# A change to a kernel

A Trainium2 kernel in raw Bass. Each change is traced through the code before it is run; then its result is given, and at the end why.

## The inputs

From the reference program:

~~~python
kernel_name = 'mk_perceiver_d1_seqx_r8_78c792'
~~~

The reference program's inputs, by name, type and shape:

~~~text
x: float32 [16, 64, 512]
ctx_4096: float32 [16, 128, 512]
L0_xattn_Wq: float32 [4096, 512]
L0_xattn_Wk: float32 [1024, 512]
L0_xattn_Wv: float32 [1024, 512]
L0_xattn_Wd: float32 [512, 4096]
L0_attn_Wq: float32 [512, 512]
L0_attn_bq: float32 [512]
L0_attn_Wk: float32 [512, 512]
L0_attn_bk: float32 [512]
L0_attn_Wv: float32 [512, 512]
L0_attn_bv: float32 [512]
L0_attn_Wo: float32 [512, 512]
L0_attn_bo: float32 [512]
L0_ffn_W_base: float32 [512, 512]
L0_ffn_b_base: float32 [512]
L0_ffn_W_gate: float32 [8, 512]
L0_ffn_W_thr: float32 [1, 512]
L0_ffn_b_thr: float32 [1]
L0_ffn_A: float32 [8, 16, 512]
L0_ffn_B: float32 [8, 512, 16]
~~~

## The kernel

This version passes the check below. Parts that the changes do not touch are left out, as marked.

~~~python
from contextlib import ExitStack
import concourse.bass as bass
from concourse import mybir
F32 = mybir.dt.float32
F32R = mybir.dt.float32r
ALU = mybir.AluOpType
ACT = mybir.ActivationFunctionType
AXX = mybir.AxisListType.X
P = 128
B, S, D = 16, 64, 512
KT = D // P
TOK = B * S
NT = TOK // P
HALF = TOK // 2
HB = B // 2
DH = 128
NKV = 8
# ... lines 18 to 35 left out
K_TILES = [(0, 0), (1, 0), (2, 0), (3, 0), (0, 1), (1, 1), (2, 1), (3, 1),
           (4, 0), (5, 0), (4, 1), (5, 1), (6, 0), (7, 0), (6, 1), (7, 1)]
NKT = len(K_TILES)
# ... lines 39 to 45 stand in the diff
RES = [(0, 0), (1, 1), (1, 0), (0, 1)]
Q0 = NKT
def build(nc, x, ctxT, w_k, w_v, w_q, w_d, w_s, w_o, w_b, w_ag, w_eb, consts, bias_cols, bias_rows, b_thr,
          kscr, vscr, out):
    es = ExitStack()
    with es:
        def sem(name):
            return es.enter_context(nc.semaphore(name))
        def sb(stack, name, shape, dt=F32):
            return stack.enter_context(nc.sbuf_tensor(name, shape, dt))
        X = sb(es, "X", [P, NT, D])
        raw8 = sb(es, "raw8", [P, 8, 256])
        sm4 = [sb(es, f"sm{i}", [P, 512]) for i in range(4)]
# ... lines 59 to 74 left out
        t1 = [sb(es, f"t1{i}", [P, HALF]) for i in range(2)]
        sw = [sb(es, f"sw{i}", [P, HALF]) for i in range(2)]
        xs = ExitStack()
        x7 = sb(xs, "x7", [P, 7, 2, 1024], F32R)
        w7 = [sb(xs, f"w7{i}", [P, 2, 7 * 256], F32R) for i in range(2)]
        qr = sb(xs, "qr", [P, B, REP, S])
        kr = sb(xs, "kr", [P, B, S])
        cq = [sb(xs, f"cq{i}", [P, HALF]) for i in range(2)]
        u2 = sb(xs, "u2", [P, HALF])
        pc = sb(xs, "pc", [P, HALF])
# ... lines 85 to 99 left out
        cT = sb(p1, "cT", [P, KT, TOK])
        cxh = sb(p1, "cxh", [P, KT, TOK], F32R)
        cxl = sb(p1, "cxl", [P, KT, TOK], F32R)
# ... lines 103 to 113 stand in the diff
        piece_src = [w_k[0], w_k[1], w_v[0], w_v[1], w_k[2], w_k[3], w_v[2], w_v[3]]
        raw2 = [raw8[:, 4 * i:4 * i + 4, :].rearrange("p n c -> p (n c)") for i in range(2)]
        ws7 = ExitStack()
# ... lines 117 to 125 left out
        vts = sb(ss, "vts", [P, HALF])
# ... lines 127 to 162 left out
        def pb(name):
            return es.enter_context(nc.psum_tensor(name, [P, 2, 512], F32))
        pj, sc, tp, pv = pb("pj"), pb("sc"), pb("tp"), pb("pv")
# ... lines 166 to 169 left out
        s_ks = [sem(f"s_ks{i}") for i in range(2)]
        s_vs = [sem(f"s_vs{i}") for i in range(2)]
        s_rq = sem("s_rq")
# ... lines 173 to 178 left out
        ln_var, ln_rstd, ln_xn, ln_t = sem("ln_var"), sem("ln_rstd"), sem("ln_xn"), sem("ln_t")
        chi, clo = sem("chi"), sem("clo")
        phi, plo_p, plo_d = sem("phi"), sem("plo_p"), sem("plo_d")
        kproj, vproj, vcp = sem("kproj"), sem("vproj"), sem("vcp")
        ln_cp, tdone, x7hi = sem("ln_cp"), sem("tdone"), sem("x7hi")
        x_done = sem("x_done")
        wsum, whi, wlo = sem("wsum"), sem("whi"), sem("wlo")
        stp, cadd, pcp = sem("stp"), sem("cadd"), sem("pcp")
        t1_done, swp, sin_done, rope = sem("t1_done"), sem("swp"), sem("sin_done"), sem("rope")
        wd_hi, wd_lo = sem("wd_hi"), sem("wd_lo")
        tp_t, tp_c = sem("tp_t"), sem("tp_c")
        scored, masked, maxed, subbed = sem("scored"), sem("masked"), sem("maxed"), sem("subbed")
# ... lines 191 to 194 left out
        ln_hi, ln2_lo, ln3_lo = sem("ln_hi"), sem("ln2_lo"), sem("ln3_lo")
        proj, pj_act = sem("proj"), sem("pj_act")
        zeroed, bq_done = sem("zeroed"), sem("bq_done")
        vt_t, vc_done = sem("vt_t"), sem("vc_done")
# ... lines 199 to 215 left out
        N_SM = 4 * NKV
        N_SS = SCH * NSU
        XD0 = 7
        N_PAIR = 2 * NKV
        k_bank = [pj[:, 0, :], pj[:, 1, :], tp[:, 0, :], tp[:, 1, :]]
        A_BANK, B_BANK, C_BANK, T_BANK = pj[:, 0, :], pj[:, 1, :], tp[:, 1, :], tp[:, 0, :]
# ... lines 222 to 229 left out
        def q_out(p, k):
            r, h = RES[k]
            return qr[:, h * HB:(h + 1) * HB, 2 * p + r, :]
        def bs(ap):
            return ap.rearrange("p (b s) -> p b s", s=S)
# ... lines 235 to 249 left out
            width = late[i][3]
            n = late[i][1].shape[1]
            return raw2[i % 2][:, 0:n * width].rearrange("p (k c) -> p k c", k=n)
# ... lines 253 to 259 stand in the diff
            if n < NT:
                return cq[n % 2][:, :]
            return ((t1[1], sw[1], t1[0], sw[0]), sm4)[n // NT - 1][n % 4][:, :]
        def fin_bank(i):
# ... lines 264 to 271 stand in the diff
            def load_x(i):
                sp.dma_start(X[:, 2 * i:2 * i + 2, :], x[:, 2 * i:2 * i + 2, :]).then_inc(s_x[i], 16)
            def load_ctx(half, i):
                c = slice(half * HALF, (half + 1) * HALF)
                sp.dma_start(cT[:, 2 * i:2 * i + 2, c], ctxT[:, 2 * i:2 * i + 2, c]).then_inc(s_ctx[2 * half + i], 16)
            def load_piece(j):
                sp.dma_start(raw2[j % 2], piece_src[j]).then_inc(s_w[j % 2], 16)
            def spill_k(ki):
                g, h = K_TILES[ki]
                sp.wait_ge(rope, ki + 1)
                sp.dma_start(kscr[g, :, h * HALF:(h + 1) * HALF], kst[ki % 2][:, :]).then_inc(s_ks[ki % 2], 16)
            def spill_v(vi):
                sp.wait_ge(vcp, vi + 1)
                g = 4 * (vi // NT)
                sp.dma_start(vscr[g:g + 4, :, vi % NT, :].rearrange("g p d -> p g d"),
                             vst[vi % 2][:, :].rearrange("p (g d) -> p g d", g=4)).then_inc(s_vs[vi % 2], 16)
            def load_q(n, p, raw=raw8):
                sp.dma_start(raw[:, 0:4, :].rearrange("p n c -> p (n c)"), w_q[n, p]).then_inc(s_rq, 16)
# ... lines 290 to 295 left out
            load_piece(0)
            load_ctx(0, 0)
            load_ctx(0, 1)
            load_piece(1)
# ... lines 300 to 302 left out
            sp.wait_ge(plo_d, 1)
            load_piece(2)
            sp.wait_ge(plo_p, 1)
            load_piece(3)
            for i in range(4):
# ... lines 308 to 317 stand in the diff
                    sp.wait_ge(plo_d, 7)
# ... lines 319 to 334 stand in the diff
                load_d(0, i)
            for i in range(2):
# ... lines 337 to 344 stand in the diff
                    load_q(g + 2, 0)
                sp.wait_ge(scored, 4 * g + 4)
                load_kr(g + 1)
# ... lines 348 to 352 left out
                if not last:
                    sp.wait_ge(wlo, 4 * g + 10)
                    load_q(g + 2, 1)
                sp.wait_ge(pv_t, 4 * g + 4)
                load_vv(g + 1, 1)
            with sp.Fori(0, NKV - 2) as g:
# ... lines 359 to 364 left out
            sp.wait_ge(wlo, 2 * N_PAIR)
# ... lines 366 to 370 left out
            sp.wait_ge(wd_lo, 2 * NKV)
# ... lines 372 to 384 left out
        def _(pool):
# ... lines 386 to 391 left out
            def piece_lo(j):
                pool.wait_ge(phi, j + 1)
                pool.tensor_tensor(pieces[j][:, 1], raw2[j % 2].rearrange("p (k c) -> p k c", k=pieces[j].shape[2]),
                                   pieces[j][:, 0].bitcast(F32), ALU.subtract).then_inc(plo_p, 1)
            def rope_sin(par, n):
                pool.wait_ge(swp, n + 1)
                pool.tensor_tensor(bs(sw[par][:, :]), bs(sw[par][:, :]), rep(cst[:, C_SIN:C_SIN + S], HB),
                                   ALU.mult).then_inc(sin_done, 1)
            def rope_add(par, n, o):
                pool.wait_ge(t1_done, n + 1)
                pool.wait_ge(sin_done, n + 1)
                pool.tensor_tensor(o, bs(t1[par][:, :]), bs(sw[par][:, :]), ALU.add).then_inc(rope, 1)
            def rope_k(ki):
                rope_sin(ki % 2, ki)
# ... lines 406 to 416 stand in the diff
                s3 = bs(sm4[c][:, :])
                pool.tensor_tensor(s3, s3, per_group(mx[:, c, :], 8), ALU.subtract).then_inc(subbed, 1)
            def normalise(n, c):
                pool.wait_ge(recd, n + 1)
                s3 = bs(sm4[c][:, :])
                pool.tensor_tensor(s3, s3, per_group(rz[:, c, :], 8), ALU.mult).then_inc(normed, 1)
            pool.wait_ge(mh_set, 1)
            piece_lo(1)
            pool.wait_ge(s_const, 16)
            for ki in range(NKT):
# ... lines 427 to 434 stand in the diff
                    if i - 1 in FIRST_DVE:
                        pool.wait_ge(rope, Q0 + i)
                    rope_add(i % 2, Q0 + i, q_out(p, k))
            def head(g, n, more, first=False):
# ... lines 439 to 441 left out
                    normalise(4 * g + c, c)
                for c in range(2, 4):
                    subtract_max(4 * g + c, c)
# ... lines 445 to 451 stand in the diff
                        for c in range(2, 4):
                            normalise(4 * g + c, c)
                    if more:
                        w7_lo(2 * n + 2 + p, p)
            head(0, 1, True, True)
            with pool.Fori(1, NKV - 2) as g:
                head(g, g + 1, True)
            head(NKV - 2, NKV - 1, False)
# ... lines 460 to 462 left out
            def split_out(v):
                t, h = UNITS[v]
                pool.wait_ge(o_hi, v + 1)
                pool.tensor_tensor(al[:, t, h * HALF:(h + 1) * HALF], ot[v % 2][:, :],
                                   ah[:, t, h * HALF:(h + 1) * HALF].bitcast(F32),
                                   ALU.subtract).then_inc(o_lo, 1)
            q = 4 * (NKV - 1)
# ... lines 470 to 480 left out
            pool.wait_ge(stp, 7 * N_PAIR)
# ... lines 482 to 484 left out
            pool.wait_ge(outx, 8 * NKV)
# ... lines 486 to 492 left out
            for n in range(N_SS):
# ... lines 494 to 501 left out
                if n in BIAS_AT:
# ... lines 503 to 506 left out
                    pool.tensor_tensor(X[:, i, :], X[:, i, :], brow_o[:, :], ALU.add).then_inc(xbo, 1)
# ... lines 508 to 515 left out
            for i in range(NT):
                pool.wait_ge(ln_xn, 2 * NT + i + 1)
                pool.tensor_tensor(X[:, i, :], X[:, i, :], brow_b[:, :], ALU.add).then_inc(xbo, 1)
        @block.scalar
        def _(act):
# ... lines 521 to 531 left out
            def swap(par, src):
                act.activation(sw[par][0:64, :], src[64:128, :], ACT.Copy)
                act.activation(sw[par][64:128, :], src[0:64, :], ACT.Copy).then_inc(swp, 1)
            def swap_k(ki):
                act.wait_ge(t1_done, ki + 1)
                if ki >= 2:
                    act.wait_ge(rope, ki - 1)
                swap(ki % 2, k_bank[ki % 4])
            def ln_copy(n):
                act.wait_ge(ln_t, n + 1)
                act.activation(cT[:, :, n * P:(n + 1) * P], ln_bank(n).rearrange("p (k t) -> p k t", k=KT),
                               ACT.Copy).then_inc(ln_cp, 1)
            def v_copy(vi):
                act.wait_ge(vproj, vi + 1)
                if vi >= 2:
                    act.wait_ge(s_vs[vi % 2], 16 * (vi // 2))
                act.activation(vst[vi % 2][:, :], pv[:, vi % 2, :], ACT.Copy).then_inc(vcp, 1)
            def block_hi(i):
                if i < 2:
                    act.wait_ge(ln_cp, 4)
                elif i == 2:
                    act.wait_ge(ln_cp, NT)
                else:
                    act.wait_ge(tdone, (1, 3, 2, 4)[i - 3])
# ... lines 556 to 563 stand in the diff
            def part_copy(dst, n, bank):
                act.wait_ge(stp, n)
                act.activation(dst[:, :], bank, ACT.Copy).then_inc(pcp, 1)
            piece_hi(0)
            ctx_hi(0, range(KT))
            piece_hi(1)
            ctx_hi(1, range(KT))
# ... lines 571 to 577 stand in the diff
                        act.wait_ge(kproj, 8)
                        piece_hi(5)
                    elif i in (9, 11):
# ... lines 581 to 584 left out
                    continue
                v_copy(i)
# ... lines 587 to 604 stand in the diff
                else:
                    act.wait_ge(cadd, ready)
# ... lines 607 to 624 stand in the diff
                act.wait_ge(subbed, n + 1)
                act.activation(sm4[c][:, :], sm4[c][:, :], ACT.Exp, scale=scale).then_inc(exped, 1)
            def p_copy(q, c):
                act.wait_ge(tp_t, q + 1)
                act.activation(pt[c % 2][:, :], T_BANK, ACT.Copy).then_inc(tp_c, 1)
# ... lines 630 to 635 left out
            def head(g, n, more, first=False):
                q = 4 * g
                def turn(p, k):
                    j = 3 * p + (0, 1, 0, 2)[k]
                    swap_q(k % 2, ri(2 * n + p, k), k, A_BANK if k == 2 else cq[j % 2], 6 * n + j + 1)
                exp(q, 0, X_SCALE)
                part_copy(pc, 14 * n + 1, A_BANK)
                exp(q + 1, 1, X_SCALE)
                act.wait_ge(stp, 14 * n + 2)
                wdhi(g, 0, wdh)
                turn(0, 0)
                wdhi(g, 1, wdh)
                part_copy(u2, 14 * n + 3, A_BANK)
                exp(q + 2, 2, X_SCALE)
                p_copy(q, 0)
# ... lines 651 to 657 stand in the diff
                turn(0, 2)
                turn(0, 3)
# ... lines 660 to 666 stand in the diff
                    wdhi(g + 1, 1, wd7h)
                turn(1, 0)
# ... lines 669 to 682 stand in the diff
            head(NKV - 2, NKV - 1, False)
            def late_hi(i):
                act.wait_ge(s_l[i % 2], 16 * (i // 2 + 1))
                act.activation(late[i][1], late_raw(i), ACT.Copy).then_inc(lhi, 1)
            def ln_hi_tile(n, also=None):
                i = n % NT
                act.wait_ge(ln_t, n + 1)
                src = ln_bank(n).rearrange("p (k t) -> p k t", k=KT)
                if also is not None:
                    act.activation(also[:, :, i * P:(i + 1) * P], src, ACT.Copy)
                hi(src, xh[:, :, i * P:(i + 1) * P], ln_hi)
            def k_tile(v):
                t, h = UNITS[v]
                act.wait_ge(proj, ST * v + 1)
                src = bs(pj[:, (ST * v) % 2, :])
# ... lines 698 to 709 left out
            def v_tile(v):
                act.wait_ge(proj, ST * v + 3)
                act.activation(vts[:, :], pj[:, (ST * v + 2) % 2, :], ACT.Copy).then_inc(pj_act, 1)
            def pt_copy(n):
                act.wait_ge(pt_t, n + 1)
                act.activation(pts[n % 2][:, :], tp[:, n % 2, :], ACT.Copy).then_inc(pt_done, 1)
# ... lines 716 to 730 left out
            for par in range(2):
                act.activation(bqm[:, par, :], bcol[:, 0, :], ACT.Copy,
                               scale=cst[:, C_PAR + par:C_PAR + par + 1]).then_inc(bq_done, 1)
# ... lines 734 to 783 left out
        def _(dve):
# ... lines 785 to 795 left out
            def ln_eps(grp):
                dve.wait_ge(dve_seq, seq[0])
                c = slice(4 * grp, 4 * grp + 4)
                dve.tensor_scalar(veps[:, c], mv[:, c, 1], EPS, None, ALU.add).then_inc(ln_var, 1)
# ... lines 800 to 810 left out
            def ln_apply(n):
# ... lines 812 to 814 left out
                if n < NT:
                    if n >= 2:
                        dve.wait_ge(ln_t, n - 1)
                elif n == NT:
                    dve.wait_ge(rope, Q0 + 8 * NKV)
                elif n >= NT + 4:
                    dve.wait_ge(ln_t, n - 3)
# ... lines 822 to 825 left out
            def ln_lo(n):
                i = n % NT
                dve.wait_ge(ln_hi, n - NT + 1)
                dve.tensor_tensor(xl[:, :, i * P:(i + 1) * P], ln_bank(n).rearrange("p (k t) -> p k t", k=KT),
                                  xh[:, :, i * P:(i + 1) * P].bitcast(F32),
                                  ALU.subtract).then_inc(ln2_lo if n < 2 * NT else ln3_lo, 1)
# ... lines 832 to 843 left out
            def piece_lo(j):
                dve.wait_ge(phi, j + 1)
                dve.tensor_tensor(pieces[j][:, 1], raw2[j % 2].rearrange("p (k c) -> p k c", k=pieces[j].shape[2]),
                                  pieces[j][:, 0].bitcast(F32), ALU.subtract).then_inc(plo_d, 1)
            def t1_mul(par, n, src):
                dve.wait_ge(rope, n - 1)
                dve.tensor_tensor(bs(t1[par][:, :]), bs(src), rep(cst[:, C_COS:C_COS + S], HB),
                                  ALU.mult).then_inc(t1_done, 1)
            def t1_k(ki):
                dve.wait_ge(kproj, ki + 1)
                if ki >= 2:
                    dve.wait_ge(rope, ki - 1)
                dve.tensor_tensor(bs(t1[ki % 2][:, :]), bs(k_bank[ki % 4]), rep(cst[:, C_COS:C_COS + S], HB),
                                  ALU.mult).then_inc(t1_done, 1)
            def block_lo(i):
                dve.wait_ge(x7hi, i + 1)
                dve.tensor_tensor(x7b(i, 1), x7src[i], x7b(i, 0).bitcast(F32), ALU.subtract).then_inc(x_done, 1)
            def w7_sum(m, raw=raw8):
                dve.wait_ge(s_rq, 16 * (m + 1))
                a21, a11, a12, a22, b1, b2, b3, b4 = (raw[:, i, :] for i in range(8))
                dve.tensor_tensor(b1, a21, a22, ALU.add).then_inc(wsum, 1)
                dve.tensor_tensor(b3, a11, a21, ALU.subtract).then_inc(wsum, 1)
                dve.wait_ge(wsum, 4 * m + 1)
# ... lines 867 to 882 stand in the diff
                dve.wait_ge(pcp, copies)
                dve.wait_ge(swp, was)
                dve.tensor_tensor(cq[par][:, :], bank, copy[:, :], ALU.add).then_inc(cadd, 1)
            piece_lo(0)
            ctx_lo(0, range(KT))
            ctx_lo(1, range(KT))
            piece_lo(2)
            dve.wait_ge(s_const, 16)
            for ki in range(NKT):
# ... lines 892 to 899 stand in the diff
                    ln_apply(n + 1)
            w7_sum(0)
            ln_apply(6)
            ln_apply(7)
            def mix(i):
                b11, b21, b22, b12 = xblock(0, 0), xblock(1, 0), xblock(1, 1), xblock(0, 1)
                o, p, q = ((b11, b12, b11), (b12, b22, b12), (b22, b22, b11), (b21, b21, b22))[i]
# ... lines 907 to 912 stand in the diff
            block_lo(2)
            dve.wait_ge(tdone, 1)
            mix(2)
# ... lines 916 to 949 stand in the diff
            def mask_max(n, c):
                s3 = bs(sm4[c][:, :])
                dve.wait_ge(scored, n + 1)
                dve.tensor_tensor(s3, bs(sc[:, c % 2, :]), mask3, ALU.add).then_inc(masked, 1)
                dve.wait_ge(masked, n + 1)
                dve.tensor_reduce(mx[:, c, :], s3, AXX, ALU.max).then_inc(maxed, 1)
            def mask_max_s(n):
                c = n % 4
                dve.wait_ge(scored, N_SM + n + 1)
                dve.tensor_tensor(sm4[c][:, :].rearrange("p (a n s) -> p a n s", a=2, s=S),
                                  sc[:, :, 0:256].rearrange("p a (n s) -> p a n s", s=S), mask4,
                                  ALU.add).then_inc(masked, 1)
                dve.wait_ge(masked, N_SM + n + 1)
                dve.tensor_reduce(mx[:, c, :], bs(sm4[c][:, :]), AXX, ALU.max).then_inc(maxed, 1)
            def sum_rec(n, c):
                dve.wait_ge(exped, n + 1)
                dve.tensor_reduce(zs[:, c, :], bs(sm4[c][:, :]), AXX, ALU.add).then_inc(summed, 1)
# ... lines 967 to 977 left out
            def out_add(g, j, banks=O_BANK):
                dve.wait_ge(outx, 8 * g + j + 1)
                dve.tensor_tensor(X[:, j, :], X[:, j, :], banks[j], ALU.add).then_inc(x_done, 1)
            def head(g, n, more, first=False):
                q = 4 * g
                def c_mix(p, k):
                    m = 2 * n + p
                    if k == 0:
                        c_add(p, 7 * m + 2, 3 * m + 1, Q0 + 7 if first and p == 0 else ri(m - 1, 1) + 1, C_BANK, pc)
                    elif k == 1:
                        c_add((p + 1) % 2, 7 * m + 5, 3 * m + 3, ri(m - 1, 3) + 1, A_BANK, pc)
                    else:
                        c_add(p, 7 * m + 7, 3 * m + 2, ri(m, 0) + 1, C_BANK, u2)
                def t1_q(p, k):
                    m = 2 * n + p
                    if k == 2:
                        dve.wait_ge(stp, 7 * m + 6)
                        t1_mul(0, ri(m, 2), A_BANK)
                    else:
                        j = (0, 1, 0, 2)[k]
                        dve.wait_ge(cadd, 3 * m + j + 1)
                        t1_mul(k % 2, ri(m, k), cq[(p + j) % 2][:, :])
# ... lines 1000 to 1003 left out
                sum_rec(q + 1, 1)
                t1_q(0, 0)
# ... lines 1006 to 1012 stand in the diff
                c_lo(q, 0)
                wd_split(g, 1, wdh, wdl)
# ... lines 1015 to 1022 left out
                if more:
                    w7_sum(2 * n + 2)
# ... lines 1025 to 1030 left out
                c_mix(1, 1)
                t1_q(1, 1)
                c_lo(q + 2, 2)
# ... lines 1034 to 1039 stand in the diff
                out_add(g, 4)
                if more:
                    out_add(g, 5)
# ... lines 1043 to 1045 left out
            with dve.Fori(1, NKV - 2) as g:
                head(g, g + 1, True)
            head(NKV - 2, NKV - 1, False)
            def out_stats(i):
                dve.wait_ge(x_done, XD0 + 8 * (NKV - 1) + i + 1)
                ln_stats(i)
            q, g = 4 * (NKV - 1), NKV - 1
            dve.wait_ge(stp, 7 * N_PAIR)
# ... lines 1054 to 1101 left out
            def vc_copy(v):
# ... lines 1103 to 1110 left out
                last.then_inc(vc_done, 1)
            def select_out(n):
# ... lines 1113 to 1119 left out
                dve.tensor_scalar(o3, src[:, :, 0, :], cst[:, C_PAR:C_PAR + 1], bcol[:, 2, t:t + 1],
                                  ALU.mult, ALU.add).then_inc(ssel1, 1)
# ... lines 1122 to 1124 left out
                dve.scalar_tensor_tensor(ot[v % 2][:, c * P:(c + 1) * P].rearrange("p (b q) -> p b q", q=S),
                                         src[:, :, 1, :], cst[:, C_PAR + 1:C_PAR + 2], o3,
                                         ALU.mult, ALU.add).then_inc(ssel, 1)
            def out_add_s(i):
                dve.wait_ge(outp, i + 1)
                dve.wait_ge(xbo, i + 1)
                dve.tensor_tensor(X[:, i, :], X[:, i, :], pj[:, i % 2, :], ALU.add).then_inc(sadd, 1)
# ... lines 1132 to 1166 left out
            def hg_copy(i):
                dve.wait_ge(hg_t, i + 1)
                dve.tensor_copy(hg[:, 2 * i:2 * i + 2, :],
                                sc[:, i % 2, 0:2 * (P + NG)].rearrange("p (a c) -> p a c", a=2)).then_inc(hg_c, 1)
# ... lines 1171 to 1183 left out
            dve.tensor_scalar(gt[:, :], hg[:, :, P + NE], bthr[:, 0:1], None, ALU.add).then_inc(gate, 1)
# ... lines 1185 to 1208 left out
            for i in range(NT):
                dve.wait_ge(fin_t, i + 1)
                dve.wait_ge(xbo, NT + i + 1)
                dve.tensor_tensor(X[:, i, :], X[:, i, :], fin_bank(i), ALU.add).then_inc(fin, 1)
        @block.tensor
        def _(pe):
            def ln_tile(n):
# ... lines 1216 to 1218 left out
                last.then_inc(ln_t, 1)
            def k_tile(ki):
# ... lines 1221 to 1226 left out
                elif ki:
                    pe.wait_ge(plo_d, (1, None, 4, 5)[piece])
                if h == 1:
                    pe.wait_ge(clo, 2 * KT)
                if ki >= 4:
                    pe.wait_ge(t1_done, ki - 3)
# ... lines 1233 to 1236 left out
                for n, (k, part) in enumerate(order):
                    if ki == 0:
                        if n == 0:
                            pe.wait_ge(phi, 1)
                        if n == KT:
                            pe.wait_ge(plo_d, 1)
# ... lines 1243 to 1247 left out
                last.then_inc(kproj, 1)
            def v_tile(vi):
                gg, i = vi // NT, vi % NT
                tok = slice(i * P, (i + 1) * P)
                pe.wait_ge(plo_d, 3 + 4 * gg)
                if vi >= 2:
                    pe.wait_ge(vcp, vi - 1)
                for k in range(KT):
                    for part, (a, r) in enumerate(((cxh, 0), (cxh, 1), (cxl, 0))):
                        last = pe.matmul(pv[:, vi % 2, :], a[:, k, tok], wv[gg][:, r, k, :],
                                         start=(k == 0 and part == 0), stop=(k == KT - 1 and part == 2))
                last.then_inc(vproj, 1)
# ... lines 1260 to 1263 left out
            def product(bank, p, w, xb, start, stop):
                for k in range(2):
                    wh, wl = (w7[p][:, i, w * 256 + k * P:w * 256 + (k + 1) * P] for i in range(2))
                    mh, ml = (x7[:, xb, i, k * HALF:(k + 1) * HALF] for i in range(2))
                    for part, (a, r) in enumerate(((wh, mh), (wh, ml), (wl, mh))):
                        last = pe.matmul(bank, a, r, start=(start and k == 0 and part == 0),
                                         stop=(stop and k == 1 and part == 2), skip_group_check=True)
                return last
            pe.wait_ge(warm_set, 1)
            for _ in range(WARM_UP):
                pe.matmul(pv[:, 0, :], x7[:, 0, 0, 0:P], x7[:, 0, 0, P:640], start=True, stop=True)
            for t, i in PHASE1:
                if t == "k":
                    k_tile(i)
                else:
                    v_tile(i)
# ... lines 1280 to 1312 stand in the diff
                if h == 1:
                    pe.wait_ge(masked, 4 * g + j - 1)
                else:
                    pe.wait_ge(x_done, XD0 + 8 * g - 3 + (0 if held else c))
                for b in range(4):
                    bb = 8 * h + 4 * c + b
                    for hp in range(2):
                        blk = (b // 2 * 2 + hp) * 2 + b % 2
                        for r in range(2):
                            last = pe.matmul(sc[64 * r:64 * r + 64, c, blk * S:(blk + 1) * S],
                                             qr[:, bb, 2 * hp + r, :], kr[:, bb, :], start=True, stop=True)
                last.then_inc(scored, 1)
            def p_transposes(g, j):
                pe.wait_ge(normed, 4 * g + j + 1)
                for b in range(4):
                    last = pe.transpose(T_BANK[:, b * P:(b + 1) * P], sm4[j][:, b * P:(b + 1) * P], ident)
                last.then_inc(tp_t, 1)
            def pv_x(g, j):
# ... lines 1331 to 1336 left out
                for bp in range(2):
                    for bo in range(2):
                        rows, cols = slice(64 * bo, 64 * bo + 64), slice(bp * 256, (bp + 1) * 256)
                        last = pe.matmul(pv[:, bo, cols], vv[rows, 4 * h + 2 * c + bp, :], pt[c][rows, cols],
                                         start=True, stop=True)
                last.then_inc(pv_t, 1)
            def out_x(g, j, banks=O_BANK, wh=wdh, wl=wdl):
# ... lines 1344 to 1347 left out
                for r in range(REP):
                    if j == 0 and r % 2 == 0:
                        pe.wait_ge(wd_lo, 2 * g + r // 2 + 1)
                    for part, (a, w) in enumerate(((ch, wh), (cl, wh), (ch, wl))):
# ... lines 1352 to 1354 left out
            def head(g, n, more, first=False):
                def free(m):
                    pe.wait_ge(t1_done, ri(m - 1, 2) + 1)
                    pe.wait_ge(swp, ri(m - 1, 2) + 1)
# ... lines 1359 to 1370 stand in the diff
                product(C_BANK, 0, W_12, X_21, True, True).then_inc(stp, 1)
                if first:
                    pe.wait_ge(rope, ri(m, 0))
                scores_x(g, 2)
                scores_x(g, 3)
                pe.wait_ge(cadd, 3 * m + 1)
                product(A_BANK, 0, W_S2, X_T2, False, False).then_inc(stp, 1)
                p_transposes(g, 0)
                product(C_BANK, 0, W_S1, X_T1, True, False).then_inc(stp, 1)
                pe.wait_ge(pcp, 3 * m + 2)
                product(A_BANK, 0, W_S3, X_T3, False, False).then_inc(stp, 1)
                pv_x(g, 0)
                pe.wait_ge(cadd, 3 * m + 2)
                product(A_BANK, 0, W_22, X_T4, False, True).then_inc(stp, 1)
                p_transposes(g, 1)
                product(C_BANK, 0, W_S4, X_22, False, True).then_inc(stp, 1)
# ... lines 1387 to 1390 left out
                pe.wait_ge(wlo, 2 * m + 2)
                free(m)
                product(A_BANK, 1, W_11, X_11, True, False).then_inc(stp, 1)
                pe.wait_ge(masked, 4 * g + 3)
                out_x(g, 1)
                pe.wait_ge(cadd, 3 * m)
                product(C_BANK, 1, W_12, X_21, True, True).then_inc(stp, 1)
                pe.wait_ge(masked, 4 * g + 4)
                out_x(g, 2)
                pe.wait_ge(cadd, 3 * m + 1)
                product(A_BANK, 1, W_S2, X_T2, False, False).then_inc(stp, 1)
# ... lines 1402 to 1404 left out
                product(C_BANK, 1, W_S1, X_T1, True, False).then_inc(stp, 1)
                pe.wait_ge(pcp, 3 * m + 2)
                product(A_BANK, 1, W_S3, X_T3, False, False).then_inc(stp, 1)
                pv_x(g, 2)
                pe.wait_ge(cadd, 3 * m + 2)
                product(A_BANK, 1, W_22, X_T4, False, True).then_inc(stp, 1)
                p_transposes(g, 3)
                product(C_BANK, 1, W_S4, X_22, False, True).then_inc(stp, 1)
# ... lines 1413 to 1415 left out
                if more:
# ... lines 1417 to 1420 left out
                    pe.wait_ge(cadd, 3 * m + 3)
# ... lines 1422 to 1426 left out
            def proj_s(v, tile, first=0, end=3 * KT):
# ... lines 1428 to 1433 left out
                for m in range(first, end):
                    i, part = m // 3, m % 3
                    if k == 0:
                        i, part = (m // 2, m % 2 * 2) if m < 2 * KT else (m - 2 * KT, 1)
                        if m == 2 * KT:
                            pe.wait_ge(ln2_lo, 4)
# ... lines 1440 to 1443 left out
            def proj_s_free(k, t, h, tile):
                if k == 0:
                    pe.wait_ge(ln_hi, 4)
                    pe.wait_ge(x_done, XD0 + 8 * NKV - 3)
                elif k == 1:
                    pe.wait_ge(x_done, XD0 + 8 * NKV - 1)
                elif k == 2 * ST:
                    pe.wait_ge(ln2_lo, NT)
# ... lines 1452 to 1455 left out
            def proj_s_share(v, c):
                tiles = ([(v + 1, 2)] if 0 < v < NSU - 1 else []) + ([(v + 2, 0), (v + 2, 1)] if v + 2 < NSU else [])
                cuts = {3: (0, 9, 18, 27, 36), 2: (0, 0, 8, 16, 24), 1: (0, 6, 12, 12, 12), 0: (0,) * 5}[len(tiles)]
                for i, (n, tile) in enumerate(tiles):
                    first, end = (min(max(cuts[c + j] - 3 * KT * i, 0), 3 * KT) for j in range(2))
# ... lines 1461 to 1469 left out
            def scores_s(n):
# ... lines 1471 to 1474 left out
                pe.wait_ge(masked, N_SM + n)
# ... lines 1476 to 1483 left out
            def p_transposes_s(n):
                pe.wait_ge(normed, N_SM + n + 1)
                if n == 0:
                    pe.wait_ge(vc_done, 1)
                elif n % SCH == 0:
                    pe.wait_ge(vc_done, n // SCH + 1)
                if n >= 2:
                    pe.wait_ge(pt_done, n - 1)
                for i in range(4):
                    last = pe.transpose(tp[:, n % 2, i * P:(i + 1) * P], sm4[n % 4][:, i * P:(i + 1) * P], ident)
                last.then_inc(pt_t, 1)
            def pv_s(n):
# ... lines 1496 to 1500 left out
                for b in range(2):
                    for t in range(2):
                        last = pe.matmul(pv[64 * t:64 * t + 64, n % 2, b * P:(b + 1) * P],
# ... lines 1504 to 1506 left out
            def ln2(i):
                if i < 2:
                    pe.wait_ge(masked, N_SM - 1 + i)
                elif i < 4:
                    pe.wait_ge(pv_lo, N_SM)
# ... lines 1512 to 1520 stand in the diff
            g = NKV - 1
            last7 = (O7_BANK, wd7h, wd7l)
            pe.wait_ge(rope, Q0 + 8 * NKV)
            pe.wait_ge(s_kr, 16 * NKV)
# ... lines 1525 to 1535 left out
            pe.wait_ge(cadd, 3 * N_PAIR)
# ... lines 1537 to 1574 left out
            def ln3(i):
                if i == 0:
                    pe.wait_ge(masked, N_SM + N_SS)
# ... lines 1578 to 1580 left out
            def out_s(i, first=0, end=3 * KT):
# ... lines 1582 to 1584 left out
                for m in range(first, end):
# ... lines 1586 to 1594 left out
            def out_s_free(i):
# ... lines 1596 to 1601 left out
                    pe.wait_ge(pj_act, ST * NSU - 1 + i)
                else:
# ... lines 1604 to 1613 stand in the diff
                    m = OUT_SHARE * (n - OUT_AT)
                    out_s(m // (3 * KT), m % (3 * KT), m % (3 * KT) + OUT_SHARE)
# ... lines 1616 to 1618 left out
            def hidden(i):
# ... lines 1620 to 1626 left out
                o = sc[:, i // 2 % 2, (i % 2) * (P + NG):(i % 2 + 1) * (P + NG)]
# ... lines 1628 to 1750 left out
~~~

## The check

Each version is built for the chip and then run in the instruction-level simulator with its race detector on. The run must end, and the outputs must be finite and agree with the reference within bounds. A version can fail by a data race, a semaphore race, a deadlock, NaN or inf, wrong values, a read of memory that it has not written, or a refusal by the build. The simulator fills memory that was never written with NaN and refuses most reads of bytes that still belong to an earlier tile.

## Change 1, to the kernel above

~~~diff
--- before.py
+++ after.py
@@ -39,7 +39,7 @@
 NVT = 2 * NT
 PHASE1 = [("k", i) for i in range(6)] + [(t, i) for v in range(5) for t, i in
                                          (("v", v), ("k", 6 + 2 * v), ("k", 7 + 2 * v))] + \
-         [("v", i) for i in range(5, NVT)]
+         [("v", i) for i in range(5, 12)]
 LN_AT = 3
 W_11, W_12, W_22, W_S1, W_S2, W_S3, W_S4 = range(7)
 X_11, X_21, X_22, X_T1, X_T2, X_T3, X_T4 = range(7)
@@ -103,11 +103,10 @@
         p1.close()
         wv = [wv0, wv1]
         f2 = ExitStack()
-        sb(f2, "gap_f2", [P, 120 * 256])
+        sb(f2, "gap_f2", [P, 100 * 256])
         raw8b = sb(f2, "raw8b", [P, 8, 256])
-        u2b = sb(f2, "u2b", [P, HALF])
-        pcb = sb(f2, "pcb", [P, HALF])
         f2.close()
+        pcb, u2b = sm4[0], sm4[1]
         kst, vst = sm4[0:2], sm4[2:4]
         pieces = [wk[0][:, :, :, :], wk[1][:, :, :, :], wv0[:, :, 0:2, :], wv0[:, :, 2:4, :],
                   wk[0][:, :, :, :], wk[1][:, :, :, :], wv1[:, :, 0:2, :], wv1[:, :, 2:4, :]]
@@ -253,7 +252,7 @@
         def ln_bank(n):
             if n < NT:
                 return sc[:, n % 2, :]
-            t, b = (((sc, 0), (sc, 1), (pv, 0), (pv, 1)), ((pv, 0), (pv, 1), (sc, 1), (tp, 1)),
+            t, b = (((sc, 0), (sc, 1), (pv, 0), (pv, 1)), ((pv, 0), (pv, 1), (tp, 1), (tp, 0)),
                     ((sc, 0), (sc, 1), (tp, 0), (tp, 1)), ((tp, 0), (tp, 1), (tp, 0), (tp, 1)))[n // 4 - 2][n % 4]
             return t[:, b, :]
         def ln_tmp(n):
@@ -264,8 +263,8 @@
             return (pj, pv, tp)[i // 2 % 3][:, i % 2, :]
         def ri(m, k):
             return Q0 + 4 * m + k
-        FIRST = [(0, 0), (1, 0), (0, 2), (1, 2), (0, 1), (1, 1), (0, 3), (1, 3)]
-        FIRST_DVE = (5, 7)
+        FIRST = [(0, 0), (1, 0), (0, 1), (0, 2), (1, 2), (1, 1), (0, 3), (1, 3)]
+        FIRST_DVE = (3, 5, 7)
         block = es.enter_context(nc.Block())
         @block.sync
         def _(sp):
@@ -308,10 +307,13 @@
                 load_x(i)
             sp.dma_start(bcol[:, :, :], bias_cols).then_inc(s_cols, 16)
             sp.dma_start(bthr[:, :], b_thr).then_inc(s_cols, 16)
+            for j in (4, 5):
+                sp.wait_ge(plo_d, j - 2)
+                load_piece(j)
             for ki in range(NKT):
                 spill_k(ki)
-                if ki in (1, 2, 6, 8):
-                    j = {1: 4, 2: 5, 6: 6, 8: 7}[ki]
+                if ki in (6, 8):
+                    j = {6: 6, 8: 7}[ki]
                     sp.wait_ge(plo_d, j - 2)
                     load_piece(j)
                 if ki == 12:
@@ -319,16 +321,17 @@
                     load_q(0, 0)
                 if ki % 2 and ki >= 5:
                     spill_v((ki - 5) // 2)
+            sp.wait_ge(ln_t, NT)
+            load_q(0, 1, raw8b)
             for vi in range(6, NVT):
                 spill_v(vi)
-                if vi == 8:
+                if vi == 7:
                     sp.wait_ge(wlo, 2)
-                    load_q(0, 1)
-                elif vi == 13:
-                    sp.wait_ge(wlo, 4)
-                    load_q(1, 1)
+                    sp.wait_ge(wsum, 8)
+                    load_q(1, 0)
             for i in range(2):
                 sp.wait_ge(s_ks[i], 16 * NKT // 2)
+            sp.wait_ge(wlo, 4)
             load_kr(0)
             sp.wait_ge(vproj, NVT)
             for i in range(2):
@@ -337,8 +340,8 @@
                 sp.wait_ge(s_vs[i], 16 * NVT // 2)
             for i in range(2):
                 load_vv(0, i)
-            sp.wait_ge(x_done, XD0)
-            load_q(1, 0, raw8b)
+            sp.wait_ge(wlo, 6)
+            load_q(1, 1)
             def head(g, last):
                 if not last:
                     sp.wait_ge(wlo, 4 * g + 8)
@@ -406,11 +409,11 @@
                 if ki >= 2:
                     pool.wait_ge(s_ks[ki % 2], 16 * (ki // 2))
                 rope_add(ki % 2, ki, bs(kst[ki % 2][:, :]))
-            def w7_lo(m, p):
+            def w7_lo(m, p, raw=raw8):
                 pool.wait_ge(whi, m + 1)
                 for i in range(2):
                     c = slice(i * 896, (i + 1) * 896)
-                    pool.tensor_tensor(w7[p][:, 1, c], raw8[:, 1:8, :].rearrange("p n c -> p (n c)")[:, c],
+                    pool.tensor_tensor(w7[p][:, 1, c], raw[:, 1:8, :].rearrange("p n c -> p (n c)")[:, c],
                                        w7[p][:, 0, c].bitcast(F32), ALU.subtract).then_inc(wlo, 1)
             def subtract_max(n, c):
                 pool.wait_ge(maxed, n + 1)
@@ -427,8 +430,8 @@
                 rope_k(ki)
                 if ki in (5, 7):
                     ln_pow((ki - 5) // 2)
-            for m in range(2):
-                w7_lo(m, m % 2)
+            w7_lo(0, 0, raw8)
+            w7_lo(1, 1, raw8b)
             for i, (p, k) in enumerate(FIRST):
                 rope_sin(i % 2, Q0 + i)
                 if i not in FIRST_DVE:
@@ -445,7 +448,8 @@
                 for p in range(2):
                     for k in range(4):
                         rope_sin(k % 2, ri(2 * n + p, k))
-                        rope_add(k % 2, ri(2 * n + p, k), q_out(p, k))
+                        if more or p == 0 or k < 2:
+                            rope_add(k % 2, ri(2 * n + p, k), q_out(p, k))
                         if first and p == 0 and k == 0:
                             w7_lo(3, 1)
                     if p == 0:
@@ -556,8 +560,8 @@
                 if i == 5:
                     act.wait_ge(vproj, NVT)
                 hi(x7src[i], x7b(i, 0), x7hi)
-            def w7_hi(m, p, free, raw=raw8):
-                act.wait_ge(wsum, 4 * m + 4 if raw is raw8 else 16)
+            def w7_hi(m, p, raw, free):
+                act.wait_ge(wsum, 4 * m + 4)
                 if free is not None:
                     act.wait_ge(stp, free)
                 hi(raw[:, 1:8, :].rearrange("p n c -> p (n c)"), w7[p][:, 0, :], whi)
@@ -571,7 +575,7 @@
             piece_hi(2)
             for t, i in PHASE1:
                 if t == "k":
-                    if i == 6:
+                    if i == 4:
                         act.wait_ge(kproj, 6)
                         piece_hi(4)
                     elif i == 8:
@@ -587,18 +591,17 @@
                 if LN_AT <= i < LN_AT + 4:
                     ln_copy(2 * (i - LN_AT))
                     ln_copy(2 * (i - LN_AT) + 1)
-                if i in (5, 6):
-                    block_hi(i - 5)
-                elif i == 7:
+                if i == 5:
+                    block_hi(0)
+                    act.wait_ge(kproj, NKT)
+                    w7_hi(0, 0, raw8, None)
+                elif i == 6:
+                    block_hi(1)
+                elif i == 8:
+                    w7_hi(1, 1, raw8b, None)
                     block_hi(2)
-                    act.wait_ge(kproj, NKT)
-                    w7_hi(0, 0, None)
-                elif i in (9, 11):
-                    block_hi((i - 3) // 2)
                 elif i == 10:
-                    w7_hi(1, 1, None)
-            block_hi(5)
-            block_hi(6)
+                    block_hi(3)
             def swap_q(par, n, k, src, ready):
                 if k == 2:
                     act.wait_ge(t1_done, n + 1)
@@ -607,18 +610,27 @@
                 act.wait_ge(rope, n - 1)
                 swap(par, src)
             part_copy(pc, 1, A_BANK)
+            for i in range(2):
+                act.wait_ge(s_ks[i], 16 * NKT // 2)
             part_copy(pcb, 3, B_BANK)
             swap_q(0, Q0, 0, cq[0], 1)
+            v_copy(12)
+            swap_q(1, Q0 + 1, 0, cq[1], 2)
+            block_hi(4)
+            v_copy(13)
             part_copy(u2, 5, A_BANK)
-            swap_q(1, Q0 + 1, 0, cq[1], 2)
             part_copy(u2b, 6, B_BANK)
-            part_copy(pc, 7, A_BANK)
-            part_copy(pcb, 8, B_BANK)
-            swap_q(0, Q0 + 2, 2, A_BANK, None)
-            swap_q(1, Q0 + 3, 2, B_BANK, None)
-            swap_q(0, Q0 + 4, 1, cq[0], 3)
+            v_copy(14)
+            v_copy(15)
+            block_hi(5)
+            block_hi(6)
+            part_copy(pc, 7, C_BANK)
+            part_copy(pcb, 8, T_BANK)
+            swap_q(0, Q0 + 2, 1, cq[0], 3)
+            swap_q(1, Q0 + 3, 2, A_BANK, None)
+            swap_q(0, Q0 + 4, 2, B_BANK, None)
+            w7_hi(2, 0, raw8, 13)
             swap_q(1, Q0 + 5, 1, cq[1], 4)
-            w7_hi(2, 0, 13, raw8b)
             swap_q(0, Q0 + 6, 3, cq[0], 5)
             swap_q(1, Q0 + 7, 3, cq[1], 6)
             def exp(n, c, scale):
@@ -651,7 +663,7 @@
                 part_copy(pc, 14 * n + 4, C_BANK)
                 exp(q + 3, 3, X_SCALE)
                 if first:
-                    w7_hi(3, 1, 14)
+                    w7_hi(3, 1, raw8, 14)
                 c_hi(q, 0)
                 turn(0, 1)
                 p_copy(q + 1, 1)
@@ -660,7 +672,7 @@
                 c_hi(q + 1, 1)
                 part_copy(pc, 14 * n + 8, A_BANK)
                 if more:
-                    w7_hi(2 * n + 2, 0, 14 * n + 7)
+                    w7_hi(2 * n + 2, 0, raw8, 14 * n + 7)
                 else:
                     act.wait_ge(stp, 14 * n + 7)
                     wdhi(g + 1, 0, wd7h)
@@ -669,14 +681,17 @@
                 part_copy(u2, 14 * n + 10, A_BANK)
                 p_copy(q + 2, 2)
                 part_copy(pc, 14 * n + 11, C_BANK)
+                if not more:
+                    turn(1, 1)
                 c_hi(q + 2, 2)
-                turn(1, 1)
+                if more:
+                    turn(1, 1)
                 p_copy(q + 3, 3)
                 turn(1, 2)
                 c_hi(q + 3, 3)
                 turn(1, 3)
                 if more:
-                    w7_hi(2 * n + 3, 1, 14 * n + 14)
+                    w7_hi(2 * n + 3, 1, raw8, 14 * n + 14)
             head(0, 1, True, True)
             with act.Fori(1, NKV - 2) as g:
                 head(g, g + 1, True)
@@ -867,16 +882,17 @@
                 dve.tensor_tensor(b2, b1, a11, ALU.subtract).then_inc(wsum, 1)
                 dve.wait_ge(wsum, 4 * m + 3)
                 dve.tensor_tensor(b4, a12, b2, ALU.subtract).then_inc(wsum, 1)
+            def rope_add_q(par, n, o):
+                dve.wait_ge(t1_done, n + 1)
+                dve.wait_ge(sin_done, n + 1)
+                dve.wait_ge(rope, n)
+                dve.tensor_tensor(o, bs(t1[par][:, :]), bs(sw[par][:, :]), ALU.add).then_inc(rope, 1)
             def rope_add(i):
-                p, k = FIRST[i]
-                dve.wait_ge(t1_done, Q0 + i + 1)
-                dve.wait_ge(sin_done, Q0 + i + 1)
-                dve.wait_ge(rope, Q0 + i)
-                dve.tensor_tensor(q_out(p, k), bs(t1[i % 2][:, :]), bs(sw[i % 2][:, :]), ALU.add).then_inc(rope, 1)
+                rope_add_q(i % 2, Q0 + i, q_out(*FIRST[i]))
             def w7_lo(m, p, i):
                 dve.wait_ge(whi, m + 1)
                 c = slice(i * 896, (i + 1) * 896)
-                dve.tensor_tensor(w7[p][:, 1, c], raw8b[:, 1:8, :].rearrange("p n c -> p (n c)")[:, c],
+                dve.tensor_tensor(w7[p][:, 1, c], raw8[:, 1:8, :].rearrange("p n c -> p (n c)")[:, c],
                                   w7[p][:, 0, c].bitcast(F32), ALU.subtract).then_inc(wlo, 1)
             def c_add(par, products, copies, was, bank, copy):
                 dve.wait_ge(stp, products)
@@ -892,8 +908,8 @@
                 t1_k(ki)
                 if ki in (3, 5):
                     stats_half((ki - 3) // 2)
-                elif ki in (0, 6, 8, 9, 11):
-                    piece_lo({0: 3, 6: 4, 8: 5, 9: 6, 11: 7}[ki])
+                if ki in (0, 3, 8, 9, 11):
+                    piece_lo({0: 3, 3: 4, 8: 5, 9: 6, 11: 7}[ki])
                 if ki in (9, 12, 14):
                     n = {9: 0, 12: 2, 14: 4}[ki]
                     ln_apply(n)
@@ -907,6 +923,7 @@
                 dve.tensor_tensor(o, p, q, ALU.subtract).then_inc(tdone, 1)
             block_lo(0)
             block_lo(1)
+            w7_sum(1, raw8b)
             dve.wait_ge(ln_cp, NT)
             mix(0)
             mix(1)
@@ -916,34 +933,36 @@
             dve.wait_ge(tdone, 3)
             mix(3)
             block_lo(3)
-            w7_sum(1)
-            block_lo(4)
-            block_lo(5)
-            block_lo(6)
-            A2, C2 = B_BANK, pv[:, 0, :]
+            A2, C2 = B_BANK, T_BANK
+            dve.wait_ge(wlo, 4)
             for p, (c, copy) in enumerate(((C_BANK, pc), (C2, pcb))):
                 c_add(p, 2 + 2 * p, 1 + p, NKT, c, copy)
                 dve.wait_ge(cadd, 1 + p)
                 t1_mul(p, Q0 + p, cq[p][:, :])
+            block_lo(4)
             w7_sum(2)
-            w7_sum(3, raw8b)
-            for p, a in enumerate((A_BANK, A2)):
-                dve.wait_ge(stp, 9 + p)
-                t1_mul(p, Q0 + 2 + p, a)
-            for p, (c, copy) in enumerate(((C_BANK, pc), (C2, pcb))):
-                c_add(p, 11 + p, 5 + p, Q0 + 1 + p, c, copy)
-                dve.wait_ge(cadd, 3 + p)
-                t1_mul(p, Q0 + 4 + p, cq[p][:, :])
-            c_add(0, 13, 3, Q0 + 5, C_BANK, u2)
+            block_lo(5)
+            block_lo(6)
+            c_add(0, 9, 5, Q0 + 1, A_BANK, pc)
+            dve.wait_ge(cadd, 3)
+            t1_mul(0, Q0 + 2, cq[0][:, :])
+            c_add(1, 10, 6, Q0 + 2, A2, pcb)
+            dve.wait_ge(stp, 11)
+            t1_mul(1, Q0 + 3, A_BANK)
+            dve.wait_ge(stp, 12)
+            t1_mul(0, Q0 + 4, A2)
+            rope_add(3)
+            c_add(0, 13, 3, Q0 + 3, C_BANK, u2)
+            t1_mul(1, Q0 + 5, cq[1][:, :])
+            w7_lo(2, 0, 0)
+            w7_lo(2, 0, 1)
+            dve.wait_ge(cadd, 5)
+            t1_mul(0, Q0 + 6, cq[0][:, :])
             dve.wait_ge(t1_done, Q0 + 6)
             c_add(1, 14, 4, Q0 + 6, C2, u2b)
-            dve.wait_ge(cadd, 5)
-            t1_mul(0, Q0 + 6, cq[0][:, :])
-            w7_lo(2, 0, 0)
             rope_add(5)
             dve.wait_ge(cadd, 6)
             t1_mul(1, Q0 + 7, cq[1][:, :])
-            w7_lo(2, 0, 1)
             rope_add(7)
             for i in range(2):
                 dve.wait_ge(s_vs[i], 16 * NVT // 2)
@@ -1006,7 +1025,7 @@
                 mask_max(q + 2, 2)
                 mask_max(q + 3, 3)
                 if first:
-                    dve.wait_ge(wlo, 6)
+                    w7_sum(3)
                 wd_split(g, 0, wdh, wdl)
                 c_mix(0, 1)
                 t1_q(0, 1)
@@ -1034,6 +1053,9 @@
                 t1_q(1, 2)
                 c_mix(1, 3)
                 t1_q(1, 3)
+                if not more:
+                    for k in range(2, 4):
+                        rope_add_q(k % 2, ri(2 * n + 1, k), q_out(1, k))
                 c_lo(q + 3, 3)
                 if more:
                     w7_sum(2 * n + 3)
@@ -1280,33 +1302,35 @@
                     if LN_AT <= i < LN_AT + 4:
                         ln1(2 * (i - LN_AT))
                         ln1(2 * (i - LN_AT) + 1)
-            A2, C2 = B_BANK, pv[:, 0, :]
+            A2, C2 = B_BANK, T_BANK
             pe.wait_ge(t1_done, NKT)
             pe.wait_ge(swp, NKT)
             for p, (a, c) in enumerate(((A_BANK, C_BANK), (A2, C2))):
                 pe.wait_ge(wlo, 2 + 2 * p)
                 pe.wait_ge(x_done, 2)
-                if p:
-                    pe.wait_ge(vcp, NVT)
                 product(a, p, W_11, X_11, True, False).then_inc(stp, 1)
                 product(c, p, W_12, X_21, True, True).then_inc(stp, 1)
+            v_tile(12)
+            v_tile(13)
             for p, a in enumerate((A_BANK, A2)):
                 pe.wait_ge(x_done, 5)
                 pe.wait_ge(pcp, 1 + p)
                 product(a, p, W_S2, X_T2, False, False).then_inc(stp, 1)
+            v_tile(14)
+            v_tile(15)
+            for p, c in enumerate((C_BANK, C2)):
+                pe.wait_ge(cadd, 1 + p)
+                product(c, p, W_S1, X_T1, True, False).then_inc(stp, 1)
             for p, a in enumerate((A_BANK, A2)):
                 pe.wait_ge(x_done, 6)
                 pe.wait_ge(pcp, 3 + p)
                 product(a, p, W_S3, X_T3, False, False).then_inc(stp, 1)
             for p, a in enumerate((A_BANK, A2)):
                 pe.wait_ge(x_done, 7)
-                pe.wait_ge(pcp, 5 + p)
+                pe.wait_ge(cadd, 3 + p)
                 product(a, p, W_22, X_T4, False, True).then_inc(stp, 1)
             for p, c in enumerate((C_BANK, C2)):
-                pe.wait_ge(cadd, 1 + p)
-                product(c, p, W_S1, X_T1, True, False).then_inc(stp, 1)
-            for p, c in enumerate((C_BANK, C2)):
-                pe.wait_ge(cadd, 3 + p)
+                pe.wait_ge(pcp, 5 + p)
                 product(c, p, W_S4, X_22, False, True).then_inc(stp, 1)
             def scores_x(g, j, held=False):
                 h, c = j // 2, j % 2
@@ -1359,12 +1383,13 @@
                 def added(j):
                     pe.wait_ge(x_done, XD0 + 8 * g + j + 1)
                 m = 2 * n
-                pe.wait_ge(rope, Q0 + 4 if first else ri(m, 0))
+                pe.wait_ge(rope, Q0 + 5 if first else ri(m, 0))
                 pe.wait_ge(s_kr, 16 * (g + 1))
                 scores_x(g, 0)
                 scores_x(g, 1)
                 pe.wait_ge(wlo, 2 * m + 2)
-                free(m)
+                if not first:
+                    free(m)
                 product(A_BANK, 0, W_11, X_11, True, False).then_inc(stp, 1)
                 pe.wait_ge(cadd, 3 * m)
                 added(-1)
@@ -1512,9 +1537,9 @@
                 elif i < 6:
                     pe.wait_ge(ln2_lo, i - 1)
                 elif i == 6:
-                    pe.wait_ge(masked, N_SM + 3)
+                    pe.wait_ge(x_done, XD0 + 8 * NKV)
                 else:
-                    pe.wait_ge(x_done, XD0 + 8 * NKV)
+                    pe.wait_ge(vc_done, 1)
                 ln_tile(NT + i)
             def added(g, j):
                 pe.wait_ge(x_done, XD0 + 8 * g + j + 1)
@@ -1604,10 +1629,10 @@
                     pe.wait_ge(sadd, i - 1)
             for n in range(N_SS):
                 v, c = n // SCH, n % SCH
+                if n == 0:
+                    pe.wait_ge(ln2_lo, NT)
                 p_transposes_s(n)
                 proj_s_share(v, c)
-                if n == 0:
-                    pe.wait_ge(ln2_lo, NT)
                 if n + 3 < N_SS:
                     scores_s(n + 3)
                 if n >= OUT_AT:
~~~

### Trace

1. The hunks, in order.
   - PHASE1 drops v tiles 12 to 15.
   - `raw8b` moves to byte 102400 of `f2`. `pcb, u2b` become `sm4[0], sm4[1]`, which are also `kst`.
   - `ln_bank` 14 and 15 move to `tp`.
   - FIRST is reordered and FIRST_DVE gains index 3.
   - SP issues pieces 4 and 5 and all four early `load_q` in new places.
   - Pool's `w7_lo` takes `raw`. Its last-head rope adds for p=1, k=2,3 leave for DVE.
   - ACT has new orders for `piece_hi(4)`, `w7_hi`, `block_hi`, copies and swaps.
   - DVE has new orders for `piece_lo(4)`, sums, `c_add` and `t1_mul`.
   - PE gets `C2 = T_BANK`, late v tiles and S1 before S3. `free` is skipped first.
   - `ln2` waits change, and the `ln2_lo` wait moves ahead of `p_transposes_s(0)`.

2. Space and aliasing. `xs` holds x7 57344, w7 2 x 14336 and qr 16384 bytes (REP 4, as `scores_x` indexes), so kr starts at 102400, cq0 at 106496, cq1 at 108544, and u2 at 110592. If `f2` shares the `xs` base (those lines are left out), `raw8b` covers kr and both cq exactly. Could it clobber them?
   - cq as `ln_tmp` is finished by `sp.wait_ge(ln_t, NT)`.
   - kr waits with `sp.wait_ge(wlo, 4)` before `load_kr(0)`.
   - DVE waits `wlo, 4` before the first `c_add`.

   Every sharer is guarded.

3. Do the `s_rq` loads overlap? Load 1 follows `ln_t` 8, which needs `ln_apply(7)`. That comes after `w7_sum(0)` on DVE, so the wait for 16 was already passed. Load 2 waits `wsum, 8`, so `w7_sum(1)` has seen 32, and `wlo, 2` frees raw8. Load 3 waits `wlo, 6`, after `w7_sum(2)` saw 48. No increment can fill another wait.

4. Pieces. `plo_d` counts pieces 0,2,3,4,5,6,7. Load 4 waits 2 (piece 2 read raw2[0]); load 5 waits 3. ACT at k=4 waits `kproj, 6`. Can that stall? Tiles 4 and 5 need `t1_done` 1 and 2, and swaps 0 to 3 precede it. DVE at ki=3 waits phi 5 with t1_k(3) already issued, so no cycle shows. K_TILES 4 and 5 are groups 0 and 1, the last users of old `wk[0]`.

5. Initial q products on PE: stp 1 A, 2 C, 3 A2, 4 C2, 5/6 S2, 7/8 S1, 9/10 S3, 11/12 W_22, 13/14 S4.
   - cadd 1 and 2 read C and C2; S1 waits `cadd, 1 + p`.
   - ACT copies S1 as pcp 5/6. DVE adds A at stp 9/10 to it, giving cadd 3/4.
   - W_22 waits cadd 3/4 and S4 waits pcp 5/6, so each overwritten bank has been read.
   - S1 now runs after `x_done` 5. `block_hi`'s `(1, 3, 2, 4)` with the mixes gives T1, T2, T3, T4 as blocks 3 to 6, so T1 and T2 are ready.

6. `t1_mul(1, Q0 + 5, cq[1])` has no direct cadd 4 wait, and the Trainium skill's VectorE page says the DRAIN does not make a same-engine read after write safe. Is it ordered? DVE earlier waited `stp, 12`; PE issued that product only after `cadd, 4`. The write had completed.

7. Swaps. Index 2 reads cq[0] at cadd 3, 3 reads A, 4 reads B, 5 reads cq[1], and 6 and 7 read cadd 5 and 6. `c_add(0,13,3,Q0+3)` waits for swap 2, and `c_add(1,14,4,Q0+6)` for swap 5. `rope_add(3)` waits rope Q0+3, and Pool waits Q0+4 before index 4. The single counter stays ordered across engines.

8. ACT, PE and DVE cycle check. `w7_hi(0)` waits wsum 4, after ln copies 4 and 5, enough for DVE's chain. `w7_hi(1)` at v 8 needs load 1, which needs spill 5 and ln_t 8, both earlier. `block_hi(4)` precedes `v_copy(13)`; PE S2 waits x_done 5, which DVE supplies. v 15 needs vcp 14, then `block_hi(5)` sees vproj 16. The chain advances.

9. pcb and u2b on kst: ACT waits both `s_ks` at 128 before the first copy, so the spills have been read. Attention writes sm4[0], sm4[1] from DVE after its own wait for `cadd, 6`, the count of its last `c_add` that reads them.

10. v tiles 12 to 15 now follow writes of pc, cq and two qr tiles, once made only after every v tile. Do cxh, cxl or wv1 lie under qr or pc? The layout lines are left out. Old pcb and u2b at 131072 were moved to sm4, which fits cxh lying high, above `qr` and `pc`. Likewise `w7_hi(0)` now runs after v 5, before v 6 and 7. No printed line shows an overlap; this stays unproven.

11. wlo: Pool makes 1 to 4. DVE waits `wlo, 4`, then makes 5 and 6 after whi 3 (stp 13 frees w7[0]). Pool's 7 and 8 need whi 4, hence `w7_sum(3)`, later on DVE. `w7_sum(3)` needs load 3, which waits 6.

12. First head: `rope, Q0 + 5` covers indices 0,1,3,4, which are h=0 of both r, all that `scores_x` 0 and 1 read. It also proves A and B read, so `free` is not needed. T_BANK is written only after normed 1, past cadd 6.

13. Last head: Pool's adds stop at k=1, giving rope ri(m,2). `t1_mul` and the swap of k=3 need exactly that. DVE then adds k=2 with `rope, n`, and k=3 after it. Pool still does both sines. ACT's earlier `turn(1, 1)` needs cadd from stp 7m+5, issued before `pv_x(g, 2)`; no cycle.

14. ln2: tile 6 takes tp1 after the last x output add. Tile 7 takes tp0 after `vc_done` 1, and `ln2_lo` 8 now precedes `p_transposes_s(0)`, which overwrites tp0. The place where `ln2(7)` is called against the v transposes is left out; a call before them would deadlock, and nothing printed shows that.

15. The riskiest printed access is raw8b over cq and kr, closed by `ln_t, NT` and `wlo, 4`. Residual doubt sits in hidden layout (a race) and hidden ln2 placement. The forecast is a pass.

Verdict before the run: it passes the check (chance of passing: 70 in 100).

### Result

The version passed the check. It also gave the right result on a Trainium2 chip.

## Why change 1 passed

A near version failed with a semaphore race:

~~~text
SemaphoreRace: SP (I-130) increments semaphore 118:s_rq from 32 to 48 and is not ordered after DVE (I-1903)'s wait for it >= 32, which can be met by SP (I-124) (incremented it to 32) and also by this update: on hardware the wait may pass after either.
~~~

From that version to this one:

~~~diff
--- before.py
+++ after.py
@@ -328,4 +328,5 @@
                 if vi == 7:
                     sp.wait_ge(wlo, 2)
+                    sp.wait_ge(wsum, 8)
                     load_q(1, 0)
             for i in range(2):
~~~

The easiest place to break is the shared counter `s_rq`. Load `load_q(0, 1, raw8b)` takes it from 16 to 32, and `load_q(1, 0)` takes it from 32 to 48. `w7_sum(1, raw8b)` waits `s_rq` for 32. Before the third load, `sp.wait_ge(wlo, 2)` shows that Pool finished `w7_lo(0, 0, raw8)`. That chain goes back to `w7_sum(0)` only and says nothing about the wait for 32.

The near version lacked `sp.wait_ge(wsum, 8)`, and its message reports that hole: I-130 raises 32 to 48 unordered after the wait of I-1903. By value and code, I-130 is `load_q(1, 0)` and I-124 the load of `raw8b`.

`wsum` reaches 8 only when `w7_sum(1, raw8b)` has ended, so its wait has passed. The second load, `load_q(0, 1, raw8b)`, is safe because `w7_sum(0)` precedes `ln_apply(7)`, which `ln_t` at `NT` needs. The last load waits `wlo, 6`, made on DVE after `w7_sum(2)` met 48.

The deciding rule, that an increment which could wrongly meet a wait must be ordered after that wait or after the increments the wait counts, fits the message. The Trainium skill's DMA page adds that two DMAs in flight on one semaphore can fill each other's count. A chip run of the near version is not run.

The trace in hindsight. The forecast was right. Step 3 decided it: it names `wsum, 8` and tests each later load against the earlier wait. Step 1 is false in "all four early `load_q` in new places": `load_q(0, 0)` stays at `ki == 12`, so three move. Its "`ln_bank` 14 and 15 move to `tp`" is wrong for 15, which was already in `tp` and only goes from bank 1 to bank 0. Step 10 is false in "Old pcb and u2b at 131072": with a gap of 122880 bytes and 8192 for `raw8b`, `u2b` was at 131072 and `pcb` at 133120. Steps 10 and 14 left hidden layout and the place of `ln2(7)` open; the pass shows no overlap or deadlock there in the simulator, and the chip run gave the right result.

To carry over. When a change moves DMA loads that share one completion semaphore, check before each load that the engine has passed its wait on the previous count, or that the loads this wait counts have completed; a wait that only proves the target buffer free may trace back to an older load.
